# A change to a kernel

A Trainium2 kernel in raw Bass. Each change is traced through the code before it is run; then its result is given, and at the end why.

## The inputs

From the reference program:

~~~python
kernel_name = 'mk_xattn_ffn_d1_seqx_r8_18c863'
~~~

The reference program's inputs, by name, type and shape:

~~~text
x: float32 [8, 128, 512]
ctx_4096: float32 [8, 128, 512]
mask_1x1xSxS2_bk0: bool [1, 1, 128, 128]
L0_xattn_Wq: float32 [512, 4096]
L0_xattn_Wk: float32 [512, 1024]
L0_xattn_Wv: float32 [512, 1024]
L0_xattn_Wo: float32 [4096, 512]
L0_ffn_w1: float32 [1376, 512]
L0_ffn_w2: float32 [1376, 512]
L0_ffn_w3: float32 [512, 1376]
~~~

## The kernel

This version passes the check below. Parts that the changes do not touch are left out, as marked.

~~~python
import numpy as np
import concourse.bass as bass
import concourse.mybir as mybir
B, S, D = 8, 128, 512
TOK = B * S
KT = D // 128
NKV, G, DH = 8, 4, 128
NQ = NKV * G
HID = 1376
# ... lines 10 to 16 stand in the diff
EPS = 1e-5
# ... lines 18 to 21 left out
def nf4_constants():
# ... lines 23 to 25 left out
    for i in range(15):
        d = np.float32(code[i + 1] - code[i])
        for c in (d, np.nextafter(d, np.float32(9)), np.nextafter(d, np.float32(-9))):
            if np.float32(code[i] + c) == code[i + 1]:
                steps.append(float(c))
# ... lines 31 to 37 stand in the diff
    BOUNDS, STEPS = nf4_constants()
    ctx = ExitStack()
    with ctx:
        def sem(name):
            return ctx.enter_context(nc.semaphore(name))
        def sb(name, shape, dt=f32, where=ctx):
            return where.enter_context(nc.sbuf_tensor(name, shape, dt))
        y = sb("y", [128, B, D])
# ... lines 46 to 53 stand in the diff
        bnd = sb("bnd", [128, 15])
        mv = sb("mv", [128, B, 2])
        veps = sb("veps", [128, B])
        half_neg = sb("half_neg", [128, B])
        guess = sb("guess", [128, B])
        corr = sb("corr", [128, B])
        rstd = sb("rstd", [128, B])
# ... lines 61 to 69 stand in the diff
        with ExitStack() as start:
            early = sb("early", [128, 8, 512], f32, start)
        with ExitStack() as down:
            w3h = sb("w3h", [128, HT, D], f32r, down)
        xh = sb("xh", [128, KT, TOK], f32r)
        xl = sb("xl", [128, KT, TOK], f32r)
        with ExitStack() as ffn:
            hh = sb("hh", [128, HT, TOK], f32r, ffn)
            hl = sb("hl", [128, HT, TOK], f32r, ffn)
            with ExitStack() as down:
                w3l = sb("w3l", [128, HT, D], f32r, down)
# ... lines 81 to 85 left out
        vcur = sb("vcur", [128, B, DH + 1])
# ... lines 87 to 92 stand in the diff
        wqh = sb("wqh", [128, G, KT, 128], f32r)
        wql = sb("wql", [128, G, KT, 128], f32r)
# ... lines 95 to 123 left out
        ks_d = nc.dram_tensor("ks_scratch", (NKV, 2, 128, 512), f32, kind="Internal").ap()
# ... lines 125 to 137 stand in the diff
        piece_hi, piece_lo, piece_lo_dve = sem("piece_hi"), sem("piece_lo"), sem("piece_lo_dve")
        k_out = [sem(f"k_out{i}") for i in range(8)]
        v_out = [sem(f"v_out{i}") for i in range(4)]
        k_in = [sem("k_in0"), sem("k_in1")]
        v_in = [sem("v_in0"), sem("v_in1")]
        nf_in, nf_max, nf_norm, nf_above = sem("nf_in"), sem("nf_max"), sem("nf_norm"), sem("nf_above")
        nf_acc, nf_scaled, nf_out = sem("nf_acc"), sem("nf_scaled"), sem("nf_out")
# ... lines 145 to 147 left out
        proj_done, cs_done, roped = sem("proj_done"), sem("cs_done"), sem("roped")
        swapped = [sem("swapped0"), sem("swapped1")]
        vproj_done, v_copied = sem("vproj_done"), sem("v_copied")
        logits_done, tanh_done, exp_done, weights_done = (sem("logits_done"), sem("tanh_done"), sem("exp_done"),
                                                          sem("weights_done"))
# ... lines 153 to 159 stand in the diff
        down_done, final_done, stored = sem("down_done"), sem("final_done"), sem("stored")
        block = ctx.enter_context(nc.Block())
        def wait(eng, what, value):
            if not isinstance(value, int) or value > 0:
                eng.wait_ge(what, value)
        NSTEP = NKV * B
        NUNIT = NKV * 2 * G
# ... lines 167 to 169 left out
        NK = 16
# ... lines 171 to 173 left out
        def nf_bufs(c):
            if c == 0:
                return nfv, nfa
            if c > NKV:
# ... lines 178 to 184 stand in the diff
            if n <= WO0:
                early_pool = len([m for m in range(n) if m in FIRST_POOL])
                wait(eng, piece_lo, early_pool)
# ... lines 188 to 205 left out
        STAGED = 20
        UNITS = [(0, 0), (1, 0), (0, 1), (1, 1)] + [(t, half) for t in range(2, HT) for half in range(2)]
# ... lines 208 to 211 left out
        def first_query(v):
# ... lines 213 to 238 stand in the diff
        def _(sp):
            def piece(n, src, slot):
# ... lines 241 to 253 left out
            def nf_load(c):
                if c == 1:
                    sp.wait_ge(nf_above, 15)
                else:
                    sp.wait_ge(nf_out, nf_stored(c - 2))
# ... lines 259 to 275 stand in the diff
                part = products(ru, slot)
                sp.dma_start(sw[0:64, slot, :], part[64:128, 1, :]).then_inc(swapped[slot], 16)
                sp.dma_start(sw[64:128, slot, :], part[0:64, 1, :]).then_inc(swapped[slot], 16)
# ... lines 279 to 292 left out
            sp.dma_start(mt8[:, :], mask_t).then_inc(mask_in, 16)
            for n in range(5, 16):
                first_piece(n)
# ... lines 296 to 309 stand in the diff
                if v == 8:
                    for i in range(8):
                        wait(sp, k_out[i], 32)
# ... lines 313 to 330 left out
            def head(kv):
                last = kv == NKV - 1
                for b in range(B):
# ... lines 334 to 338 left out
                    if b == 4 and not last:
                        wait(sp, av_done, j)
                        sp.dma_start(vcur[:, 0:4, 0:DH], vs_d[kv + 1, 0]).then_inc(v_in[0], 16)
                    query_swap(j + AHEAD)
# ... lines 343 to 365 stand in the diff
            sp.dma_start(vcur[:, 4:8, 0:DH], vs_d[0, 1]).then_inc(v_in[1], 16)
# ... lines 367 to 401 stand in the diff
                wait(sp, final_done, i + 1)
                sp.dma_start(out_d[b], y[:, b, :]).then_inc(stored, 16)
            wait(sp, stored, 16 * B)
        @block.tensor
        def _(pe):
# ... lines 407 to 413 left out
            def transpose4(out, src, p=128):
                for i in range(4):
                    last = nc.tensor.transpose(out[0:p, i * 128:(i + 1) * 128], src(i), tab[:, 2, :])
                return last
# ... lines 418 to 428 left out
            def out_unit(j):
                kv, b = j // B, j % B
                if b == 0:
                    split(pe, 8 * kv + 32)
                pe.wait_ge(at_lo, j + 1)
                wait(pe, y_done, j - 1)
                o, slot = prj2[j % 2][:, :], j % 4
                wh, wl = woh[kv % 2], wol[kv % 2]
                for g in range(G):
                    ah, al = ath[:, slot, g * 128:(g + 1) * 128], atl[:, slot, g * 128:(g + 1) * 128]
# ... lines 439 to 442 left out
            def first_transposes(i):
                pe.wait_ge(xn_done, i + 1)
                wait(pe, xt_lo, i)
                if i == 0:
# ... lines 447 to 452 stand in the diff
            for u in range(NK):
                half, kv = u // 8, u % 8
                wait(pe, cs_done, u - 1)
# ... lines 456 to 478 left out
                if u == 1:
                    pe.wait_ge(masks, 1)
                    pe.wait_ge(consts, 1)
                    nc.tensor.matmul(trp[:, 0:S], ones[:, :], maskf[:, :], start=True, stop=True)\
# ... lines 483 to 488 stand in the diff
                    pe.wait_ge(roped, NK + 8 * kv + 4 * h + 4)
                    pe.wait_ge(k_in[h], 16 * kv + 16)
                wait(pe, weights_done, j)
                nc.tensor.matmul(lgp[:, :], kcur[:, h, s * 128:(s + 1) * 128],
                                 qT[:, h, :, s * 128:(s + 1) * 128], start=True, stop=True).then_inc(logits_done, 1)
            for v in range(16):
# ... lines 495 to 497 left out
                wait(pe, v_copied, v - 1)
                bs = slice(b * 128, (b + 1) * 128)
                three(prj2[v % 2][:, :], [(cth[:, k, bs], ctl[:, k, bs], wch[c][:, k, :], wcl[c][:, k, :])
# ... lines 501 to 506 stand in the diff
                    if v == 15:
# ... lines 508 to 520 left out
            def head(kv):
                last = kv == NKV - 1
                for b in range(B):
# ... lines 524 to 529 left out
                    if j + 3 < NSTEP:
# ... lines 531 to 560 stand in the diff
                    pe.wait_ge(xt_lo, B + b - 1)
# ... lines 562 to 568 left out
            def hidden(n, w):
                t, half = UNITS[n]
                cs = slice(half * 512, (half + 1) * 512)
                if w == 0:
                    pe.wait_ge(wt_lo, 2 * t + 2)
                    if n in (0, 2):
                        pe.wait_ge(xt_lo, B + 4 * (half + 1))
                    wait(pe, h_done, n - 1)
                return three((prj, prj2)[w][n % 2][:, :],
# ... lines 578 to 584 stand in the diff
            pe.wait_ge(y_done, NSTEP - 1)
            hidden(0, 1).then_inc(gate_done, 1)
            hidden(1, 0)
            token_transposes(6)
# ... lines 589 to 609 stand in the diff
                p = 128 if n < HT - 1 else HLAST
                ah, al = hh[0:p, n, b * 128:(b + 1) * 128], hl[0:p, n, b * 128:(b + 1) * 128]
                nc.tensor.matmul(o, ah, w3h[0:p, n, :], start=n == 0, stop=False)
                nc.tensor.matmul(o, ah, w3l[0:p, n, :], start=False, stop=False)
# ... lines 614 to 620 stand in the diff
                for b in (0, 2, 4, 5, 1, 3, 6):
                    if n == 0 and b == 1:
# ... lines 623 to 635 stand in the diff
            last.then_inc(down_done, 1)
        @block.scalar
        def _(act):
# ... lines 639 to 673 left out
            def first_token_hi(i):
                act.wait_ge(xt_done, i + 1)
                nc.scalar.activation(xh[:, :, i * 128:(i + 1) * 128],
                                     trp[:, :].rearrange("p (k t) -> p k t", k=KT), ACT.Copy).then_inc(xt_hi, 1)
            def key_swap(u):
                act.wait_ge(proj_done, u + 1)
# ... lines 680 to 689 stand in the diff
                    act.dma_start(y[:, :, :], x_d.rearrange("b s d -> s b d")).then_inc(x_in, 16)
                if u == 4:
                    act.dma_start(nfv[:, :], nf_d[:, 0:CH]).then_inc(nf_in, 16)
# ... lines 693 to 697 left out
            for v in range(16):
                act.wait_ge(vproj_done, v + 1)
                wait(act, v_out[v % 4], 16 * (v // 4))
# ... lines 701 to 706 stand in the diff
                    nf_above_bound(0, i)
# ... lines 708 to 722 left out
            def head(kv):
                last = kv == NKV - 1
                for b in range(B):
# ... lines 726 to 734 left out
                    if j + 2 < 8 * NKV - 8:
# ... lines 736 to 741 stand in the diff
                        weight_hi(2)
                    if last and b in (4, 6):
                        token_hi(b - 4)
                        token_hi(b - 3)
# ... lines 746 to 756 stand in the diff
                                     xt_bank(b).rearrange("p (k t) -> p k t", k=KT), ACT.Copy).then_inc(xt_hi, 1)
# ... lines 758 to 761 left out
            def hidden_hi(n):
                t, half = UNITS[n]
                act.wait_ge(h_done, n + 1)
                nc.scalar.activation(hh[:, t, half * 512:(half + 1) * 512], hf[:, n % 2, :], ACT.Copy).then_inc(h_hi, 1)
# ... lines 766 to 776 stand in the diff
            weights(1)
# ... lines 778 to 807 left out
        @block.vector
# ... lines 809 to 829 stand in the diff
                if i == 0:
# ... lines 831 to 919 left out
            for u in range(NK):
# ... lines 921 to 932 left out
                if u in (4, 5, 6):
                    for b in range(2 * u - 8, 2 * u - 6):
# ... lines 935 to 940 stand in the diff
                    normalise(0, nrm)
# ... lines 942 to 944 left out
            def mask(j):
                dve.wait_ge(exp_done, j + 1)
                wait(dve, av_done, j - 1)
                nc.vector.tensor_tensor(eb[:, j % 2, :].rearrange("p (g t) -> p g t", g=G),
# ... lines 949 to 955 stand in the diff
                if 1 <= v < 5:
# ... lines 957 to 968 stand in the diff
                    .then_inc(y_done, 1)
# ... lines 970 to 973 left out
            def head(kv):
                last = kv == NKV - 1
                for b in range(B):
# ... lines 977 to 983 left out
                    nc.vector.tensor_tensor(atl[:, j % 4, :], trp[:, :], as_f32(ath[:, j % 4, :]),
                                            ALU.subtract).then_inc(at_lo, 1)
                    if j + 1 < NSTEP:
                        sums(j + 1)
# ... lines 988 to 995 stand in the diff
                    if u < NUNIT:
                        rope_parts(NK + u, u % 2, csq[:, :, :])
# ... lines 998 to 1020 left out
                    if last and b == 6:
                        dve.wait_ge(y_done, NSTEP - 2)
                        ln_moments(3, range(4, 6))
# ... lines 1024 to 1030 stand in the diff
            rope_parts(NK + AHEAD - 1, (AHEAD - 1) % 2, csq[:, :, :])
            mask(2)
# ... lines 1033 to 1049 left out
            def w3_low(n):
                m = 2 * HT + n
                p = 128 if n < HT - 1 else HLAST
                dve.wait_ge(wt_hi, m + 1)
                if n < 2:
# ... lines 1055 to 1063 stand in the diff
                if n == 1:
# ... lines 1065 to 1071 left out
                    w3_low(n - 2 * HT + 2)
# ... lines 1073 to 1080 stand in the diff
                w3_low(n)
                for c, i in nf_adds(NSTEP + 2 * HT + n - 2):
# ... lines 1083 to 1088 left out
        def _(pool):
# ... lines 1090 to 1107 left out
            def first_low(n):
                pool.wait_ge(piece_hi, n + 1)
                hi, lo = parts(n)
                nc.gpsimd.tensor_tensor(lo, source(n)[0], hi.bitcast(f32), ALU.subtract).then_inc(piece_lo, 1)
            def power(k, tokens):
# ... lines 1113 to 1128 stand in the diff
                    pool.wait_ge(k_out[u - 8], 16)
# ... lines 1130 to 1160 left out
            def head(kv):
# ... lines 1162 to 1168 stand in the diff
                    if j + 2 < 8 * NKV - 8:
                        weight_low(34 + j)
                    if j + AHEAD < NUNIT:
                        query_rope(j + AHEAD)
                    if last and b in (2, 4, 6):
                        power(b // 2, range(b - 2, b))
            for kv in range(NKV):
                head(kv)
            power(4, range(6, B))
            for n, (t, half) in enumerate(UNITS):
                cs = slice(half * 512, (half + 1) * 512)
# ... lines 1180 to 1186 stand in the diff
            nf_rescale(NKV + 3)
def kernel(x, ctx_4096, mask_1x1xSxS2_bk0, L0_xattn_Wq, L0_xattn_Wk, L0_xattn_Wv, L0_xattn_Wo,
# ... lines 1189 to 1194 left out
    wk = np.asarray(L0_xattn_Wk).reshape(KT, 128, NKV, 128).transpose(2, 1, 0, 3).reshape(8, 128, 512)
    wv = np.asarray(L0_xattn_Wv).reshape(KT, 128, 2, 512).transpose(2, 0, 1, 3).reshape(8, 128, 512)
# ... lines 1197 to 1217 stand in the diff
    build(nc, *args, out)
    r = run_bass_kernel_spmd(nc, [arrays], core_ids=[0])
    return r.results[0]["out"]
~~~

## The check

Each version is built for the chip and then run in the instruction-level simulator with its race detector on. The run must end, and the outputs must be finite and agree with the reference within bounds. A version can fail by a data race, a semaphore race, a deadlock, NaN or inf, wrong values, a read of memory that it has not written, or a refusal by the build. The simulator fills memory that was never written with NaN and refuses most reads of bytes that still belong to an earlier tile.

## Change 1, to the kernel above

~~~diff
--- before.py
+++ after.py
@@ -10,7 +10,6 @@
 HT = -(-HID // 128)
 HLAST = HID - 128 * (HT - 1)
 BLK = 64
-W3_RUNS = [[(0, 5), (21, 27)], [(5, 11), (27, 32)], [(11, 16), (32, 38)], [(16, 21), (38, 43)]]
 NFW = 11 * D
 CH = 22 * BLK
 MULT, CAP = 0.08838834764831845, 30.0
@@ -31,7 +30,7 @@
                 break
     assert len(steps) == 15
     return [float(b) for b in bounds], steps
-def build(nc, x_d, ctx_t, wk_d, wv_d, wq_d, wo_d, nf_d, mask_t, table_d, out_d):
+def build(nc, x_d, ctx_t, wk_d, wv_d, wq_d, wo_d, nf_d, nat_d, mask_t, table_d, out_d):
     from contextlib import ExitStack
     f32, f32r, u8 = mybir.dt.float32, mybir.dt.float32r, mybir.dt.uint8
     ALU, ACT, AX = mybir.AluOpType, mybir.ActivationFunctionType, mybir.AxisListType
@@ -46,8 +45,6 @@
         tab = sb("tab", [128, 3, 128])
         mt8 = sb("mt8", [128, S], u8)
         maskf = sb("maskf", [128, S])
-        nomask = sb("nomask", [128, S])
-        keep = sb("keep", [128, S])
         csq = sb("csq", [128, 2, S])
         ones = sb("ones", [128, 128])
         stat = sb("stat", [128, B, 6])
@@ -61,9 +58,12 @@
         nfv = sb("nfv", [128, CH])
         nfa = sb("nfa", [128, CH])
         nfp = sb("nfp", [128, 2, CH], u8)
-        nfm = sb("nfm", [128, 2, CH // BLK])
+        nat = sb("nat", [128, CH])
+        scl = sb("scl", [128, CH])
         nfg = sb("nfg", [128, CH // BLK])
-        nfr = sb("nfr", [128, CH // BLK])
+        tops = sb("tops", [128, 2, CH // BLK])
+        tops3 = sb("tops3", [128, 2, 4 * CH // BLK])
+        rows = sb("rows", [128, 2, 128])
         stage = sb("stage", [128, 4, 512])
         nrm = sb("nrm", [128, 2, D])
         rs = sb("rs", [128, 4])
@@ -87,6 +87,7 @@
         sb("vcur_end", [128, 120])
         sw = sb("sw", [128, 2, 512])
         eb = sb("eb", [128, 2, 512])
+        nomask, keep = eb[:, 0, 0:S], eb[:, 0, S:2 * S]
         qT = sb("qT", [128, 2, G, 512])
         with ExitStack() as ffn:
             nfw = sb("nfw", [128, CH], f32, ffn)
@@ -125,13 +126,14 @@
         vs_d = nc.dram_tensor("vs_scratch", (NKV, 2, 128, B // 2, DH), f32, kind="Internal").ap()
         dq12 = nc.dram_tensor("dq12_scratch", (128, 2 * NFW), f32, kind="Internal").ap()
         dq3 = nc.dram_tensor("dq3_scratch", (128, NFW), f32, kind="Internal").ap()
+        tops_d = nc.dram_tensor("tops_scratch", (8, 4 * CH // BLK // 2, 128), f32, kind="Internal").ap()
+        tops3_d = nc.dram_tensor("tops3_scratch", (2, 4, 4 * CH // 128, 128), f32, kind="Internal").ap()
         prjs = ctx.enter_context(nc.psum_tensor("prjs", [128, 2, 512], f32))
         bank = [ctx.enter_context(nc.psum_tensor(f"bank{i}", [128, 512], f32)) for i in range(3)]
         avp = ctx.enter_context(nc.psum_tensor("avp", [128, 2, 512], f32))
         trp = ctx.enter_context(nc.psum_tensor("trp", [128, 512], f32))
         prj, prj2, lgp = [prjs[:, 0, :], prjs[:, 1, :]], [bank[0], bank[1]], bank[2]
         key_pair = [prjs, avp]
-        trg = [lgp, trp]
         tab_in, mask_in, x_in = sem("tab_in"), sem("mask_in"), sem("x_in")
         piece_in = [sem(f"piece_in{i}") for i in range(4)]
         early_in = [sem(f"early_in{i}") for i in range(8)]
@@ -153,7 +155,9 @@
         av_done, recip_done, an_done = sem("av_done"), sem("recip_done"), sem("an_done")
         at_done, at_hi, at_lo = sem("at_done"), sem("at_hi"), sem("at_lo")
         out_done, y_done = sem("out_done"), sem("y_done")
-        wt_done, wt_hi, wt_lo = sem("wt_done"), sem("wt_hi"), sem("wt_lo")
+        wt_hi, wt_lo = sem("wt_hi"), sem("wt_lo")
+        nat_in, nf_turned, rows_done, rows_out, scale_in = (sem("nat_in"), sem("nf_turned"), sem("rows_done"),
+                                                            sem("rows_out"), sem("scale_in"))
         gate_done, silu_done, h_done, h_hi, h_lo = (sem("gate_done"), sem("silu_done"), sem("h_done"), sem("h_hi"),
                                                     sem("h_lo"))
         mask_step, key_swapped = sem("mask_step"), sem("key_swapped")
@@ -178,7 +182,15 @@
                 return [(nfw, nfa), (nfv, nfy), (nfa, nfv)][c - NKV - 1]
             return NF_BUF[(2 * c - 4) % 3], NF_BUF[(2 * c - 3) % 3]
         def nf_stored(c):
-            return 32 + 16 * c if c <= NKV else 32 * (c - NKV) + 32 + 16 * NKV
+            return 16 * (c + 1)
+        SCALES = [(1, 0), (0, 0), (1, 1)] + [x for c in range(2, 12) for x in ((1, c), (0, c - 1))] + [(0, 11)]
+        def scale_value(which, c):
+            upto = SCALES[:SCALES.index((which, c)) + 1]
+            return sum(32 if n < 8 else 64 for _, n in upto)
+        ADDS = [(c, i) for c in range(1, 12) for i in range(15)]
+        STREAM = [x for n, add in enumerate(ADDS)
+                  for x in ([(n // 9 + 2, None)] if n % 9 == 0 and n < 90 else []) + [add]]
+        LOOP_ITEMS = STREAM.index((9, 0))
         def products(ru, slot):
             return (cs_start if ru < NK + AHEAD else cs_loop)[:, slot, :, :]
         def split(eng, n):
@@ -213,26 +225,25 @@
             return {7: 0, 9: 1, 11: 2, 12: 3, 13: 4, 14: 5, 15: 6}.get(v)
         def nf_before(slot):
             if slot <= NSTEP:
-                return 122 * min(max(0, slot - 1), 55) // 55
+                return LOOP_ITEMS * min(max(0, slot - 1), 55) // 55
             if slot <= NSTEP + 2 * HT:
-                return 122 + 43 * min(max(slot - NSTEP - 2, 0), 20) // 20
-            return min(165 + max(0, 3 * (slot - NSTEP - 2 * HT) - 1), 16 * 11)
+                return LOOP_ITEMS + 34 * min(max(slot - NSTEP - 2, 0), 20) // 20
+            return min(LOOP_ITEMS + 34 + max(0, 3 * (slot - NSTEP - 2 * HT) - 1), len(STREAM))
+        def nf_items(slot):
+            return STREAM[nf_before(slot):nf_before(slot + 1)] if slot >= 0 else []
         def nf_adds(slot):
-            at = range(nf_before(slot), nf_before(slot + 1))
-            return [(1 + p // 16, p % 16 - p % 16 // 11) for p in at if p % 16 != 10]
-        def nf_prepares(slot):
-            return [c for c in range(2, 12) if nf_before(slot) <= 16 * c - 22 < nf_before(slot + 1)]
+            return [(c, i) for c, i in nf_items(slot) if i is not None]
+        def nf_tops(slot):
+            return [c for c, i in nf_items(slot) if i is None]
+        def nf_norms(slot):
+            return [c + 1 for c, i in nf_items(slot) if i == 9 and c < 11]
         def nf_finished(slot):
-            return [c for c in range(1, 12) if nf_before(slot) < 16 * c <= nf_before(slot + 1)]
+            return [c for c, i in nf_items(slot) if i == 14]
         def nf_signs(slot):
             return nf_adds(slot + 1)
         def nf_mask(c, i):
             n = 15 * c + i
             return nfp[:, n % 2, :] if c == 0 else (nfq if c <= NKV else nfz)[:, n % 5, :]
-        def wt_bank(n):
-            return prj[n % 2] if n < 2 else trg[n % 2]
-        def w3_bank(n):
-            return lgp if n == 1 else trp
         def xt_bank(b):
             return prj[b % 2][:, :] if b < 4 else avp[:, b % 2, :]
         @block.sync
@@ -259,17 +270,61 @@
                 sp.dma_start(nf_bufs(c)[0][:, :], nf_d[:, c * CH:(c + 1) * CH]).then_inc(nf_in, 16)
             def nf_store(c):
                 sp.wait_ge(nf_scaled, c + 1)
-                acc = nf_bufs(c)[1]
-                if 1 <= c <= NKV:
-                    at = (c - 1) % 2 * NFW + (c - 1) // 2 * CH
-                    sp.dma_start(dq12[:, at:at + CH], acc[:, :]).then_inc(nf_out, 16)
+                to = dq3[:, (c - 8) * CH:(c - 7) * CH] if c >= 8 else dq12[:, c % 2 * NFW + c // 2 * CH:
+                                                                           c % 2 * NFW + c // 2 * CH + CH]
+                sp.dma_start(to, nf_bufs(c)[1][:, :]).then_inc(nf_out, 16)
+            def nat_load(k):
+                wait(sp, nf_max, 3 * k - 2)
+                sp.dma_start(nat[:, :], nat_d[:, k * CH:(k + 1) * CH]).then_inc(nat_in, 16)
+            def rows_store(k):
+                sp.wait_ge(rows_done, k + 1)
+                if k < 8:
+                    sp.dma_start(tops_d[k], rows[0:44, 0, :]).then_inc(rows_out, 16)
                     return
-                at = 0
-                for lo, hi in W3_RUNS[max(0, c - NKV)]:
-                    sp.dma_start(dq3[:, 0:4 * HID].rearrange("p (a e) -> p a e", a=2)[:, :, lo * BLK:hi * BLK],
-                                 acc[:, :].rearrange("p (a e) -> p a e", a=2)[:, :, at * BLK:(at + hi - lo) * BLK])\
-                        .then_inc(nf_out, 16)
-                    at += hi - lo
+                for which in range(2):
+                    for part in range(4):
+                        to = tops3_d[which, part].rearrange("(n q a) r -> q a n r", q=2, a=2)
+                        for q, first in enumerate((part // 2, 21 + (part + 1) // 2)):
+                            for a in range(2):
+                                at = 44 * a + first
+                                sp.dma_start(to[q, a], rows[at:at + 21:2, which, :]).then_inc(rows_out, 16)
+            def scale_load(which, c):
+                if which == 0:
+                    sp.wait_ge(nf_norm, min(c + 2, 12) if c > 0 else 1)
+                    if c == 11:
+                        sp.wait_ge(nf_scaled, c)
+                else:
+                    wait(sp, nf_norm, c)
+                    wait(sp, nf_scaled, c - 1 if c > 1 else c)
+                if c < 8:
+                    sp.wait_ge(rows_out, 16 * (c + 1))
+                    for half in range(2):
+                        at = 22 * which + 11 * half
+                        sp.dma_start(scl[64 * half:64 * half + 64, :],
+                                     tops_d[c, at:at + 11, :].rearrange("r h -> (r h)").partition_broadcast(64))\
+                            .then_inc(scale_in, 16)
+                    return
+                sp.wait_ge(rows_out, 16 * 8 + 16 * 32)
+                for part in range(4):
+                    units = tops3_d[which, part, 11 * (c - 8):11 * (c - 7), :]
+                    sp.dma_start(scl[32 * part:32 * part + 32, :],
+                                 units.rearrange("u r -> (u r)").partition_broadcast(32)).then_inc(scale_in, 16)
+            def nf_transfers(slot):
+                for c in nf_norms(slot - 2):
+                    scale_load(0, c - 1)
+                for c in nf_finished(slot - 1):
+                    nf_store(c)
+                for c in nf_finished(slot - 2):
+                    if c + 2 < 12 and c + 2 != NKV + 1:
+                        nf_load(c + 2)
+                    if c + 2 < 12:
+                        scale_load(1, c + 2)
+                for k in nf_tops(slot - 2):
+                    if k < 8 or k == 11:
+                        rows_store(min(k, 8))
+                for k in nf_tops(slot - 1):
+                    if k < 11:
+                        nat_load(k + 1)
             def swap(ru, slot):
                 sp.wait_ge(cs_done, ru + 1)
                 wait(sp, roped, ru - 1)
@@ -296,14 +351,28 @@
             for u in range(NK):
                 if u > 0:
                     k_store(u - 1)
+                if u == 3:
+                    nat_load(0)
+                if u == 11:
+                    rows_store(0)
+                    nat_load(1)
+                if u == 12:
+                    scale_load(1, 0)
                 for n in {4: (16,), 5: (17,), 6: (18,), 7: (19,), 13: (20,), 14: (21,), 15: (22,)}.get(u, ()):
                     first_piece(n)
             k_store(NK - 1)
             for n in range(23, 28):
                 first_piece(n)
             for v in range(16):
+                if v == 7:
+                    scale_load(0, 0)
+                if v == 13:
+                    rows_store(1)
+                    nat_load(2)
                 if v == 14:
                     nf_load(1)
+                if v == 15:
+                    scale_load(1, 1)
                 if v == 5:
                     for n in range(28, 32):
                         piece(n, wo_d[n - WO0], n % 4)
@@ -343,23 +412,21 @@
                     if b in (1, 5) and not last:
                         wait(sp, logits_done, j + 3)
                         sp.dma_start(kcur[:, b // 4, :], ks_d[kv + 1, b // 4]).then_inc(k_in[b // 4], 16)
-                    for c in nf_finished(j - 1):
-                        nf_store(c)
-                    for c in nf_finished(j - 2):
-                        if c < NKV - 1:
-                            nf_load(c + 2)
+                    nf_transfers(j)
                     if j == 1:
                         nf_load(2)
+                    if j == 4:
+                        scale_load(1, 2)
                     if last and b == 1:
                         sp.wait_ge(proj_done, NK + NUNIT)
                         nf_load(NKV + 1)
-                        sp.wait_ge(nf_out, nf_stored(2))
+                        sp.wait_ge(nf_out, nf_stored(NKV - 1))
                         for n in range(4):
                             weights_in(n)
             def weights_in(n):
                 if n < 4:
                     split(sp, 8 * NKV + 24)
-                wait(sp, wt_done, n - 3)
+                wait(sp, wt_lo, n - 3)
                 col = (n % 2) * NFW + (n // 2) * D
                 sp.dma_start(stage[:, n % 4, :], dq12[:, col:col + D]).then_inc(piece_in[n % 4], 16)
             sp.dma_start(kcur[:, 1, :], ks_d[0, 1]).then_inc(k_in[1], 16)
@@ -367,35 +434,31 @@
             nf_store(0)
             for kv in range(NKV):
                 head(kv)
-            w3v = dq3[:, 0:4 * HID].rearrange("p (i h) -> p i h", i=4)
             def w3_in(n):
                 m = 2 * HT + n
-                cols = 128 if n < HT - 1 else HLAST
-                if n in (2, 5, 8):
-                    sp.wait_ge(nf_out, nf_stored(NKV + 1 + n // 3))
-                wait(sp, wt_done, m - 3)
-                sp.dma_start(stage[:, m % 4, :].rearrange("p (i h) -> p i h", i=4)[:, :, 0:cols],
-                             w3v[:, :, n * 128:n * 128 + cols]).then_inc(piece_in[m % 4], 16)
+                sp.wait_ge(nf_out, nf_stored(8 + ((n + 1) * D - 1) // CH))
+                wait(sp, wt_lo, m - 3)
+                sp.dma_start(stage[:, m % 4, :], dq3[:, n * D:(n + 1) * D]).then_inc(piece_in[m % 4], 16)
             for n in range(4, 6):
                 weights_in(n)
             for n in range(2 * HT):
                 if n % 2 == 0 and n + 6 < 2 * HT:
                     last_column = (n // 2 + 4) * D - 1
-                    sp.wait_ge(nf_out, nf_stored(2 * (last_column // CH) + 2))
+                    sp.wait_ge(nf_out, nf_stored(2 * (last_column // CH) + 1))
                     weights_in(n + 6)
                     weights_in(n + 7)
+                for c in nf_norms(NSTEP + n - 1):
+                    scale_load(0, c - 1)
                 for c in nf_finished(NSTEP + n - 1):
-                    if c < NKV + 2:
-                        nf_store(c)
+                    nf_store(c)
+                    if c < 11:
+                        scale_load(*((1, c + 2) if c < 10 else (0, 11)))
                 for c in nf_finished(NSTEP + n - 2):
-                    if c < NKV + 2:
+                    if c < 10:
                         nf_load(c + 2)
-            for n in range(4):
+            for n in range(8):
                 w3_in(n)
-            nf_store(NKV + 2)
-            for n in range(4, 8):
-                w3_in(n)
-            nf_store(NKV + 3)
+            nf_store(11)
             for n in range(8, HT):
                 w3_in(n)
             for i, b in enumerate((0, 2, 4, 5, 1, 3, 6, 7)):
@@ -447,6 +510,16 @@
                     pe.wait_ge(masks, 2)
                     pe.wait_ge(tab_in, 16)
                 transpose4(trp, lambda k: nrm[:, i % 2, k * 128:(k + 1) * 128]).then_inc(xt_done, 1)
+            def turn_tops(k):
+                pe.wait_ge(nf_max, 3 * k + 3 if k < 8 else 36)
+                wait(pe, rows_done, k)
+                if k < 8:
+                    out = lgp[0:44, 0:128] if k < 2 else avp[0:44, 0, 384:512]
+                    last = nc.tensor.transpose(out, tops[:, :, :].rearrange("p w b -> p (w b)"), tab[:, 2, :])
+                else:
+                    for w in range(2):
+                        last = nc.tensor.transpose(avp[0:88, w, 384:512], tops3[:, w, :], tab[:, 2, :])
+                last.then_inc(nf_turned, 1)
             pe.wait_ge(consts, 2)
             for i in range(2):
                 nc.tensor.matmul(lgp[:, 0:448], ones[:, :], vcur[:, 0:4, 0:112], start=True, stop=True)
@@ -483,6 +556,8 @@
                         .then_inc(mask_count, 1)
                 if u >= 11:
                     first_transposes(u - 11)
+                if u == 9:
+                    turn_tops(0)
             def logits(j):
                 kv, h, s = j // B, j % B // 4, j % 4
                 if s == 0:
@@ -501,6 +576,8 @@
                                           for k in range(KT)]).then_inc(vproj_done, 1)
                 if v < 3:
                     first_transposes(5 + v)
+                if v == 11:
+                    turn_tops(1)
                 u = first_query(v)
                 if u is not None:
                     pe.wait_ge(xt_lo, 8)
@@ -531,30 +608,18 @@
                         logits(j + 3)
                     if j + AHEAD < NUNIT:
                         q_unit(j + AHEAD)
-                    if last and b in (2, 3):
-                        weight_transposes(b - 2)
-                    if last and b == 5:
-                        weight_transposes(2)
+                    for k in nf_tops(j - 1):
+                        if k < 8 or k == 11:
+                            turn_tops(min(k, 8))
                     if last and b in (4, 6):
                         token_transposes(b - 4)
                         token_transposes(b - 3)
                     if j + 1 < NSTEP:
                         out_unit(j)
-            def weight_transposes(n):
-                pe.wait_ge(piece_in[n % 4], 16 * (STAGED + n // 4 + 1))
-                if n < 2:
-                    pe.wait_ge(cs_done, NK + NUNIT)
-                elif n == 2:
-                    pe.wait_ge(weights_done, NKV * B)
-                elif n == 3:
-                    pe.wait_ge(at_lo, NKV * B)
-                else:
-                    pe.wait_ge(wt_lo, n - 1)
-                transpose4(wt_bank(n), lambda k: stage[:, n % 4, k * 128:(k + 1) * 128]).then_inc(wt_done, 1)
             def token_transposes(b):
                 pe.wait_ge(xn_done, B + b + 1)
                 if b < 2:
-                    pe.wait_ge(wt_lo, b + 1)
+                    pe.wait_ge(cs_done, NK + NUNIT)
                 elif b == 4:
                     pe.wait_ge(an_done, NKV * B)
                 if b in (2, 3, 6, 7):
@@ -578,7 +643,6 @@
                              [(wgh[:, t % 2, w, k, :], wgl[:, t % 2, w, k, :], xh[:, k, cs], xl[:, k, cs])
                               for k in range(KT)])
             hidden(0, 0)
-            weight_transposes(3)
             out_unit(NSTEP - 1)
             token_transposes(4)
             token_transposes(5)
@@ -589,21 +653,7 @@
             token_transposes(7)
             pe.wait_ge(y_done, NSTEP)
             hidden(1, 1).then_inc(gate_done, 1)
-            weight_transposes(4)
-            weight_transposes(5)
-            def w3_transposes(n):
-                m = 2 * HT + n
-                p = 128 if n < HT - 1 else HLAST
-                pe.wait_ge(piece_in[m % 4], 16 * (STAGED + m // 4 + 1))
-                wait(pe, wt_lo, m if n > 2 else m - 1)
-                transpose4(w3_bank(n), lambda i: stage[:, m % 4, i * 128:i * 128 + p], p).then_inc(wt_done, 1)
             for n in range(2, len(UNITS)):
-                t, half = UNITS[n]
-                if n > 3 and half == 0 and t < HT - 1:
-                    weight_transposes(2 * t + 2)
-                    weight_transposes(2 * t + 3)
-                if n == 2 * HT - 1:
-                    w3_transposes(0)
                 hidden(n, 0)
                 hidden(n, 1).then_inc(gate_done, 1)
             def down(b, n, o):
@@ -614,7 +664,6 @@
                 return nc.tensor.matmul(o, al, w3h[0:p, n, :], start=False, stop=n == HT - 1)
             outs = [prj[0][:, :], prj[1][:, :], prj2[0][:, :], prj2[1][:, :], avp[:, 0, :], avp[:, 1, :],
                     lgp[:, :]]
-            w3_transposes(1)
             for n in range(HT):
                 pe.wait_ge(wt_lo, 2 * HT + n + 1)
                 pe.wait_ge(h_lo, units_of(n))
@@ -623,13 +672,9 @@
                         pe.wait_ge(silu_done, 2 * HT)
                     if n == 0 and b == 3:
                         pe.wait_ge(h_done, 2 * HT)
-                    if n == 0 and b == 6:
-                        pe.wait_ge(wt_lo, 2 * HT + 2)
                     last = down(b, n, outs[b])
                     if n == HT - 1:
                         last.then_inc(down_done, 1)
-                if n < HT - 2:
-                    w3_transposes(n + 2)
             pe.wait_ge(final_done, 1)
             for n in range(HT):
                 last = down(B - 1, n, outs[0])
@@ -680,10 +725,21 @@
                 pair = key_pair[u % 2]
                 nc.scalar.activation(pair[0:64, 1, :], pair[64:128, 0, :], ACT.Copy)
                 nc.scalar.activation(pair[64:128, 1, :], pair[0:64, 0, :], ACT.Copy).then_inc(key_swapped, 1)
+            def tops_rows(k):
+                act.wait_ge(nf_turned, k + 1)
+                wait(act, rows_out, 16 * k)
+                if k < 8:
+                    src = lgp[0:44, 0:128] if k < 2 else avp[0:44, 0, 384:512]
+                    op = nc.scalar.activation(rows[0:44, 0, :], src, ACT.Copy)
+                else:
+                    op = nc.scalar.activation(rows[0:88, :, :], avp[0:88, :, 384:512], ACT.Copy)
+                op.then_inc(rows_done, 1)
             for n in range(7):
                 first_hi(n)
             for u in range(NK):
                 key_swap(u)
+                if u == 10:
+                    tops_rows(0)
                 for n in {0: (7, 8), 1: (9, 10), 2: (11, 12), 3: (13, 14), 4: (15,)}.get(u, ()):
                     first_hi(n)
                 if u == 0:
@@ -701,6 +757,8 @@
                 nc.scalar.activation(vst[:, v % 4, :], prj2[v % 2][:, :], ACT.Copy).then_inc(v_copied, 1)
                 if v < 3:
                     first_token_hi(5 + v)
+                if v == 12:
+                    tops_rows(1)
                 for n in {0: (22, 23), 1: (24,), 2: (25, 26), 3: (27,)}.get(v, ()):
                     first_hi(n)
                 for i in nf_values(v + 1):
@@ -736,6 +794,9 @@
                         high(34 + j)
                     if j + 1 < NSTEP:
                         values(j + 1)
+                    for k in nf_tops(j - 1):
+                        if k < 8 or k == 11:
+                            tops_rows(min(k, 8))
                     if last and b in (2, 3):
                         weight_hi(b - 2)
                     if last and b == 5:
@@ -746,11 +807,13 @@
                     for c, i in signs[1:]:
                         nf_above_bound(c, i)
             def weight_hi(n):
-                act.wait_ge(wt_done, n + 1)
+                if n == 0:
+                    act.wait_ge(roped, NK + NUNIT)
+                act.wait_ge(piece_in[n % 4], 16 * (STAGED + n // 4 + 1))
                 if n >= 4:
                     act.wait_ge(gate_done, units_of(n // 2 - 2))
                 nc.scalar.activation(wgh[:, n // 2 % 2, n % 2, :, :],
-                                     wt_bank(n)[:, :].rearrange("p (k h) -> p k h", k=KT), ACT.Copy).then_inc(wt_hi, 1)
+                                     stage[:, n % 4, :].rearrange("p (k h) -> p k h", k=KT), ACT.Copy).then_inc(wt_hi, 1)
             def token_hi(b):
                 act.wait_ge(xt_done, B + b + 1)
                 nc.scalar.activation(xh[:, :, b * 128:(b + 1) * 128],
@@ -766,11 +829,11 @@
             def down_hi(n):
                 m = 2 * HT + n
                 p = 128 if n < HT - 1 else HLAST
-                act.wait_ge(wt_done, m + 1)
+                act.wait_ge(piece_in[m % 4], 16 * (STAGED + m // 4 + 1))
                 if n < 2:
                     act.wait_ge(gate_done, 2 * HT - 1 + n)
-                nc.scalar.activation(w3h[0:p, n, :].rearrange("h (a r q) -> h a q r", a=2, q=2),
-                                     w3_bank(n)[0:p, :].rearrange("h (a q r) -> h a q r", a=2, q=2), ACT.Copy)\
+                nc.scalar.activation(w3h[0:p, n, :].rearrange("h (a r q) -> h q a r", a=2, q=2),
+                                     stage[0:p, m % 4, :].rearrange("h (q a r) -> h q a r", a=2, q=2), ACT.Copy)\
                     .then_inc(wt_hi, 1)
             weights(0)
             high(33)
@@ -809,21 +872,22 @@
         def _(dve):
             def as_f32(ap):
                 return ap.bitcast(f32)
-            def blocks(ap):
-                return ap.rearrange("p (b e) -> p b e", e=BLK)
-            def spread(ap):
-                return ap.rearrange("p (b o) -> p b o", o=1).to_broadcast([128, CH // BLK, BLK])
-            def nf_prepare(c):
-                dve.wait_ge(nf_in, 16 * c + 16)
-                wait(dve, nf_scaled, c - 1)
-                wait(dve, nf_norm, c)
-                top = nfm[:, c % 2, :]
-                nc.vector.tensor_reduce(top, blocks(nf_bufs(c)[0][:, :]), axis=AX.X, op=ALU.max,
-                                        apply_absolute_value=True).then_inc(nf_max, 1)
-                dve.wait_ge(nf_max, 3 * c + 1)
+            def nf_top(k):
+                dve.wait_ge(nat_in, 16 * k + 16)
+                if k < 8:
+                    wait(dve, nf_turned, k)
+                    top, inverse = tops[:, 0, :], tops[:, 1, :]
+                    out = top.rearrange("p (half j) -> p j half", half=2)
+                    src = nat[:, :].rearrange("p (j half e) -> p j half e", half=2, e=BLK)
+                else:
+                    at = slice(22 * (k - 8), 22 * (k - 7))
+                    top, inverse = tops3[:, 0, at], tops3[:, 1, at]
+                    out, src = top, nat[:, :].rearrange("p (b e) -> p b e", e=BLK)
+                nc.vector.tensor_reduce(out, src, axis=AX.X, op=ALU.max, apply_absolute_value=True).then_inc(nf_max, 1)
+                dve.wait_ge(nf_max, 3 * k + 1)
                 nc.vector.scalar_tensor_tensor(nfg[:, :], top, 0.0, top, ALU.is_equal, ALU.add).then_inc(nf_max, 1)
-                dve.wait_ge(nf_max, 3 * c + 2)
-                nc.vector.reciprocal(nfr[:, :], nfg[:, :]).then_inc(nf_max, 1)
+                dve.wait_ge(nf_max, 3 * k + 2)
+                nc.vector.reciprocal(inverse, nfg[:, :]).then_inc(nf_max, 1)
             def nf_add(c, i):
                 n, acc = 15 * c + i, nf_bufs(c)[1]
                 dve.wait_ge(nf_above, n + 1)
@@ -935,6 +999,8 @@
                         nc.vector.bn_stats(stat[:, b, :], y[:, b, :])
                 if u == 7:
                     ln_moments(0, range(B), 6)
+                if u == 8:
+                    nf_top(0)
                 if u == 9:
                     ln_rstd(0, range(B))
                 if u == 10:
@@ -949,7 +1015,6 @@
                                         lgp[:, :].rearrange("p (g t) -> p g t", g=G),
                                         maskf[:, :].rearrange("p (o t) -> p o t", o=1).to_broadcast([128, G, S]),
                                         ALU.mult).then_inc(weights_done, 1)
-            nf_prepare(0)
             for v in range(16):
                 if v < 3:
                     token(5 + v)
@@ -957,12 +1022,13 @@
                     first_low(19 + 2 * v)
                 for i in nf_values(v):
                     nf_add(0, i)
+                if v == 10:
+                    nf_top(1)
                 if v == 15:
                     mask(0)
                 u = first_query(v)
                 if u is not None:
                     rope_parts(NK + u, u % 2, csq[:, :, :])
-            nf_prepare(1)
             def add_out(unit):
                 dve.wait_ge(out_done, unit + 1)
                 nc.vector.tensor_tensor(y[:, unit % 8, :], prj2[unit % 2][:, :], y[:, unit % 8, :], ALU.add)\
@@ -988,8 +1054,8 @@
                     between = max(1, len(adds) - 1)
                     for c, i in adds[1 - last:between]:
                         nf_add(c, i)
-                    for c in nf_prepares(j):
-                        nf_prepare(c)
+                    for k in nf_tops(j):
+                        nf_top(k)
                     if j + 3 < NSTEP:
                         mask(j + 3)
                     u = j + AHEAD
@@ -1024,7 +1090,7 @@
             def weight_lo(n):
                 dve.wait_ge(wt_hi, n + 1)
                 nc.vector.tensor_tensor(wgl[:, n // 2 % 2, n % 2, :, :],
-                                        wt_bank(n)[:, :].rearrange("p (k h) -> p k h", k=KT),
+                                        stage[:, n % 4, :].rearrange("p (k h) -> p k h", k=KT),
                                         as_f32(wgh[:, n // 2 % 2, n % 2, :, :]), ALU.subtract).then_inc(wt_lo, 1)
             mask(1)
             sums(0)
@@ -1055,9 +1121,9 @@
                     dve.wait_ge(h_done, 2 * HT - 1 + n)
                 if n == 2:
                     dve.wait_ge(h_lo, 2 * HT)
-                nc.vector.tensor_tensor(w3l[0:p, n, :].rearrange("h (a r q) -> h a q r", a=2, q=2),
-                                        w3_bank(n)[0:p, :].rearrange("h (a q r) -> h a q r", a=2, q=2),
-                                        as_f32(w3h[0:p, n, :]).rearrange("h (a r q) -> h a q r", a=2, q=2),
+                nc.vector.tensor_tensor(w3l[0:p, n, :].rearrange("h (a r q) -> h q a r", a=2, q=2),
+                                        stage[0:p, m % 4, :].rearrange("h (q a r) -> h q a r", a=2, q=2),
+                                        as_f32(w3h[0:p, n, :]).rearrange("h (a r q) -> h q a r", a=2, q=2),
                                         ALU.subtract).then_inc(wt_lo, 1)
             for n in range(len(UNITS)):
                 t, half = UNITS[n]
@@ -1073,8 +1139,6 @@
                 if n == 2:
                     weight_lo(4)
                     weight_lo(5)
-                for c in nf_prepares(NSTEP + n):
-                    nf_prepare(c)
                 for c, i in nf_adds(NSTEP + n):
                     nf_add(c, i)
             for n in range(2, HT):
@@ -1113,16 +1177,16 @@
                 pool.wait_ge(ln_var, k + 1)
                 bs = slice(tokens[0], tokens[-1] + 1)
                 nc.gpsimd.tensor_tensor(guess[:, bs], veps[:, bs], half_neg[:, bs], ALU.pow).then_inc(ln_guess, 1)
-            def nf_blocks(buf, by):
-                blocks = buf[:, :].rearrange("p (b e) -> p b e", e=BLK)
-                return nc.gpsimd.tensor_tensor(blocks, blocks, by.rearrange("p (b o) -> p b o", o=1)
-                                               .to_broadcast([128, CH // BLK, BLK]), ALU.mult)
+            def nf_scale(buf):
+                return nc.gpsimd.tensor_tensor(buf[:, :], buf[:, :], scl[:, :], ALU.mult)
             def nf_normalise(c):
-                pool.wait_ge(nf_max, 3 * c + 3)
-                nf_blocks(nf_bufs(c)[0], nfr[:, :]).then_inc(nf_norm, 1)
+                pool.wait_ge(nf_in, 16 * c + 16)
+                pool.wait_ge(scale_in, scale_value(1, c))
+                nf_scale(nf_bufs(c)[0]).then_inc(nf_norm, 1)
             def nf_rescale(c):
                 pool.wait_ge(nf_acc, 15 * c + 15)
-                nf_blocks(nf_bufs(c)[1], nfm[:, c % 2, :]).then_inc(nf_scaled, 1)
+                pool.wait_ge(scale_in, scale_value(0, c))
+                nf_scale(nf_bufs(c)[1]).then_inc(nf_scaled, 1)
             first_low(6)
             for u in range(NK):
                 if u >= 8:
@@ -1162,7 +1226,7 @@
                 last = kv == NKV - 1
                 for b in range(B):
                     j = 8 * kv + b
-                    for c in nf_prepares(j - 1):
+                    for c in nf_norms(j - 1):
                         nf_normalise(c)
                     for c in nf_finished(j - 1):
                         nf_rescale(c)
@@ -1180,7 +1244,7 @@
                 pool.wait_ge(h_hi, n + 1)
                 nc.gpsimd.tensor_tensor(hl[:, t, cs], hf[:, n % 2, :], hh[:, t, cs].bitcast(f32), ALU.subtract)\
                     .then_inc(h_lo, 1)
-                for c in nf_prepares(NSTEP + n):
+                for c in nf_norms(NSTEP + n):
                     nf_normalise(c)
                 for c in nf_finished(NSTEP + n):
                     nf_rescale(c)
@@ -1197,21 +1261,22 @@
     wq = np.asarray(L0_xattn_Wq).reshape(KT, 128, NQ, 128).transpose(2, 1, 0, 3).reshape(NQ, 128, 512)
     wo = np.asarray(L0_xattn_Wo).reshape(NQ, 128, D)
     w1, w2, w3 = (np.asarray(w) for w in (L0_ffn_w1, L0_ffn_w2, L0_ffn_w3))
-    parts = [np.pad(w, ((0, HT * 128 - HID), (0, 0))).reshape(HT, 128, D).transpose(1, 0, 2).reshape(128, NFW)
-             for w in (w1, w2)]
+    w12 = [np.pad(w, ((0, HT * 128 - HID), (0, 0))).reshape(HT, 128, KT, 128) for w in (w1, w2)]
+    by_unit = [w.transpose(3, 0, 2, 1).reshape(128, NFW) for w in w12]
+    by_hid = [w.transpose(1, 0, 2, 3).reshape(128, NFW) for w in w12]
+    third = np.pad(w3, ((0, 0), (0, HT * 128 - HID))).reshape(2, 128, 2, HT, 128).transpose(4, 3, 2, 0, 1)
     by_row = np.pad(w3.reshape(2, 128, 43, BLK).transpose(1, 0, 2, 3), ((0, 0), (0, 0), (0, 1), (0, 0)))
-    cols = [[b for lo, hi in runs for b in range(lo, hi)] for runs in W3_RUNS]
-    third = [by_row[:, :, (c + [43])[:11]].reshape(128, CH) for c in cols]
-    quarters = [w[:, q * CH:(q + 1) * CH] for q in range(4) for w in parts]
-    nf = np.concatenate([third[0]] + quarters + third[1:], axis=1)
+    def in_turn(ws, last):
+        return np.concatenate([w[:, q * CH:(q + 1) * CH] for q in range(4) for w in ws] + [last.reshape(128, NFW)], axis=1)
+    nf, nat = in_turn(by_unit, third), in_turn(by_hid, by_row)
     mask = f(np.asarray(mask_1x1xSxS2_bk0)[0, 0].T)
     inv = (np.float32(1.0) / np.float32(10000.0) ** (np.arange(0, DH, 2, dtype=np.float32) / np.float32(DH))).astype(np.float32)
     phase = np.tile(np.arange(S, dtype=np.float32)[None, :] * inv[:, None], (2, 1)).astype(np.float32)
     sign = np.where(np.arange(DH) < DH // 2, 1.0, -1.0)[:, None]
     table = np.stack([np.cos(phase), sign * np.sin(phase), np.eye(128)], axis=1).astype(np.float32)
-    nc = bacc.Bacc("TRN2", target_bir_lowering=False, num_devices=1)
+    nc = bacc.Bacc("TRN2", target_bir_lowering=False, num_devices=1, dynamic_dma_scratch_size=4096)
     arrays = {"x_in": f(x), "ctx_pieces": f(ct), "wk_pieces": f(wk), "wv_pieces": f(wv), "wq_pieces": f(wq),
-              "wo_pieces": f(wo), "nf_chunks": f(nf), "mask_t": mask, "tables": table}
+              "wo_pieces": f(wo), "nf_chunks": f(nf), "nf_natural": f(nat), "mask_t": mask, "tables": table}
     args = [nc.dram_tensor(name, a.shape, mybir.dt.from_np(a.dtype), kind="ExternalInput").ap()
             for name, a in arrays.items()]
     out = nc.dram_tensor("out", (B, S, D), mybir.dt.float32, kind="ExternalOutput").ap()
~~~

### Trace

1. Hunks in order.
- `W3_RUNS` goes; `build` gains `nat_d`.
- `nomask` and `keep` become views of `eb[:, 0, 0:256]`.
- `nfm` and `nfr` go; `nat`, `scl`, `tops`, `tops3`, `rows` come.
- DRAM scratch `tops_d` and `tops3_d` come; `trg` and `wt_done` go; `nat_in`, `nf_turned`, `rows_done`, `rows_out`, `scale_in` come.
- `nf_stored`, `SCALES`, `scale_value`, `STREAM`, `LOOP_ITEMS`, `nf_norms`, `nf_tops` re-time the dequantisation.
- SP: `nat_load`, `rows_store`, `scale_load`, `nf_transfers`; new `w3_in` waits.
- PE: weight transposes go; `turn_tops` writes `lgp` (k < 2), then `avp` columns 384:512.
- ACT: `tops_rows`; `weight_hi` and `down_hi` read `stage`.
- DVE: `nf_top` replaces `nf_prepare`; the low halves read `stage`.
- Pool: scaling by `scl`, waiting on `nf_in` and `scale_in`.
- Host: new layouts, and a DMA scratch size of 4096.

2. Space. Added per partition: 5632 + 5632 + 176 + 704 + 1024 = 13168 bytes. Removed: 512 + 512 + 176 + 88 = 1288. Net growth is 11880. The Trainium skill puts the descriptor carveout at 16 KiB per partition; if the parameter sets it to 4096, 12288 bytes come back. That covers the growth by 408 bytes.

3. Layout of w1 and w2. `by_hid` puts hid on partitions and (t, k, d) in columns, so 22 blocks are 11 units by 2 halves. `nf_top` stores them as half*11+j. The transpose gives 44 rows, and `at = 22 * which + 11 * half` reads 11*128 = 1408 values for 64 partitions. This matches `by_unit`, whose partition is d. Closed.

4. Layout of w3. The block is (q*1376 + 128t + p)//64. With part = p//32 that is 2t + part//2 for q = 0 and 21 + 2t + (part+1)//2 for q = 1, as in `first`. The slice `at:at+21:2` has 11 rows; its largest index is 44+23+20 = 87, inside `rows[0:88]`. The DMA count is 2*4*2*2 = 32, as in `16 * 8 + 16 * 32`. The q-outer order in `down_hi` matches `third`. Closed.

5. Is `nat` overwritten too early? `nat_load(k)` waits for `nf_max` 3k-2, which is the reduce of k-1. `tops` is rewritten after `nf_turned` k, and `rows` after `rows_out` 16k. Closed.

6. Does turn 0 run in time? SP loads at u=3, DVE reduces at u=8, PE turns at u=9, ACT copies at u=10, SP stores at u=11 and loads the scale at u=12. For turn 1, DVE is at v=10, PE at v=11, ACT at v=12 and SP at v=13. These waits point backwards. The placement of Pool's normalise 0, rescale 0 and normalise 1 is left out, so the `scale_load(1, 1)` wait for `nf_scaled` 1 cannot be fully checked.

7. Is the single `scl` safe? The order is (1,c), (0,c-1), (1,c+1). `scale_load(1,c)` waits for `nf_scaled` c-1, the rescale of c-2. `scale_load(0,c)` waits for `nf_norm` c+2, the normalise of c+1. No overwrite precedes its reader. The second wait does make SP depend on chunk c+1 being normalised, so the loads behind that need timing.

8. Timing of the stream. NSTEP is 64. Ten tops are inserted before adds 0, 9, ..., 81, so add (c,i) with n ≥ 81 has index n+10. (9,0) has n=120, so `LOOP_ITEMS` = 130. In the loop `nf_before(s)` = 130*min(s-1,55)//55.
First trip: slot 1 covers [0,2), the top of k=2. Middle trip: (1,9) has index 11 (tops 2 and 3 precede it), `nf_before(6)` = 11, so it falls in slot 6; Pool normalises 2 at j=7. Chunk 2 was loaded at j=1. No stall there.

9. Last trips. (8,9) has n = 7*15+9 = 114 and index 124. `nf_before(53)` = 130*52//55 = 122 and `nf_before(54)` = 130*53//55 = 125. So `nf_norms(53)` = [9]. Pool runs `for c in nf_norms(j - 1): nf_normalise(c)` at j=54, with c=9, and waits `pool.wait_ge(nf_in, 16 * c + 16)`, which is 160.

10. Who brings `nf_in` to 160? ACT loads chunk 0 at u=4. SP loads 1 at v=14 and 2 at j=1. Before j=57 `nf_transfers` loads c+2 for finished c = 1..6, giving chunks 3..8. That makes nine loads, 144. For c=7 the guard `c + 2 != NKV + 1` skips chunk 9, since NKV+1 = 9. Its load is the one under `if last and b == 1`, j = 57, after `proj_done`.

11. Can SP reach j=57? At j=55 it runs `nf_transfers(55)`, where `nf_norms(55 - 2)` = [9] calls `scale_load(0, 8)`. That executes `sp.wait_ge(nf_norm, min(c + 2, 12) if c > 0 else 1)`, so `nf_norm` ≥ 10. Normalises 0..8 give nine increments; the tenth is `nf_normalise(9)`. Pool holds it for `nf_in` 160, and SP issues that load only two slots later in its own order. SP at 55 waits for Pool at 54, which waits for SP at 57. Nothing printed breaks the cycle.

12. Was this already present? The removed schedule put 122 items in the loop, and `nf_prepares` for c=9 needed `nf_before(slot) <= 122 < nf_before(slot + 1)`. `nf_before` stays at 122 from slot 56 until about slot 66, so chunk 9 was normalised after the head loop, well past j=57. The new count of 130 includes (8,9), which moves that normalise ahead of its load.

13. PSUM. `turn_tops(k)` for k ≥ 2 writes `avp` bank 0, columns 384:512, partitions 0:44. The attention values also live in `avp`, and DVE and ACT appear to read them around `sums(j + 1)` and `values(j + 1)`. The skill's PSUM page says two engines on one bank × quadrant collide even at disjoint columns. The printed waits, `nf_max` and `rows_done`, do not order the turn after such reads. The bodies of `sums` and `values` and the matching PE lines are left out, so this stays possible but unproved.

14. Weighing. The layouts and the reuse of `nat`, `scl` and `rows` hold. The bank conflict in step 13 depends on lines not printed. The cycle in step 11 rests on printed arithmetic and waits and occurs on every schedule. The forecast is a deadlock near j=55, with SP on `nf_norm` 10 and Pool on `nf_in` 160.

Verdict before the run: it deadlocks (chance of passing: 4 in 100).

### Result

The version failed with a data race.

~~~text
PsumBankConflict: PSUM bank conflict (core 0): DVE READ(avp) and the earlier PE WRITE(avp) both use PSUM bank 5, partitions 0-31, and nothing orders them: the earlier instruction is PE instruction #612 and engine DVE is only synchronized with PE instructions through #598.
Prior Instruction I-1759 :  PE Matmult wait:S[rows_done]>=2 out=[dt.float32@avp_set+384:[[1024, 44], [1, 128]]] in=[dt.float32@tab_set+256:[[384, 128], [1, 128]], dt.float32@tops_set:[[44, 128], [1, 44]]] start_tensor_calc=True stop_tensor_calc=True is_transpose=True tile_size=(128, 64) tile_position=(0, 0)  update:S[nf_turned]++1
Current Instruction I-7187 : DVE Reciprocal wait:S[av_done]>=4 out=[dt.float32@rs_set:[[4, 128], [1, 4]]] in=[dt.float32@avp_set+128:[[1024, 128], [512, 2], [129, 2]]]  update:S[recip_done]++1
~~~

## Trying a fix

Step 13 found it: PE #612, waiting rows_done>=2, is turn 2 into bank 5; DVE's reciprocal, waiting av_done>=4, reads there. The turn must follow `an_done`, and later attention writes must follow ACT's copy. Step 11's cycle is mended too, by keeping (8,9) out of the head loop.

~~~diff
--- before.py
+++ after.py
@@ -191,5 +191,5 @@
         STREAM = [x for n, add in enumerate(ADDS)
                   for x in ([(n // 9 + 2, None)] if n % 9 == 0 and n < 90 else []) + [add]]
-        LOOP_ITEMS = STREAM.index((9, 0))
+        LOOP_ITEMS = STREAM.index((8, 9))
         def products(ru, slot):
             return (cs_start if ru < NK + AHEAD else cs_loop)[:, slot, :, :]
@@ -228,6 +228,6 @@
                 return LOOP_ITEMS * min(max(0, slot - 1), 55) // 55
             if slot <= NSTEP + 2 * HT:
-                return LOOP_ITEMS + 34 * min(max(slot - NSTEP - 2, 0), 20) // 20
-            return min(LOOP_ITEMS + 34 + max(0, 3 * (slot - NSTEP - 2 * HT) - 1), len(STREAM))
+                return LOOP_ITEMS + 40 * min(max(slot - NSTEP - 2, 0), 20) // 20
+            return min(LOOP_ITEMS + 40 + max(0, 3 * (slot - NSTEP - 2 * HT) - 1), len(STREAM))
         def nf_items(slot):
             return STREAM[nf_before(slot):nf_before(slot + 1)] if slot >= 0 else []
@@ -611,4 +611,5 @@
                     for k in nf_tops(j - 1):
                         if k < 8 or k == 11:
+                            pe.wait_ge(an_done, j + 2)
                             turn_tops(min(k, 8))
                     if last and b in (4, 6):
@@ -617,4 +618,7 @@
                     if j + 1 < NSTEP:
                         out_unit(j)
+                    for k in nf_tops(j - 1):
+                        if k < 8 or k == 11:
+                            pe.wait_ge(rows_done, min(k, 8) + 1)
             def token_transposes(b):
                 pe.wait_ge(xn_done, B + b + 1)
~~~

`an_done` j+2 likely covers both engines' reads of unit j+1; `rows_done` covers ACT's copy before unit j+2. With 124 + 40 items, chunk 9 is normalised at slot 66, after its load at j=57, and the tail still starts at 164. Chunk 8 now finishes at slot 68, before SP's scale load for chunk 10. No space is added. The left-out attention order and a further hidden fault are the main risks. Chance of passing: 72 in 100.

The patched version passed the check.

The pass confirms the patch as a whole (it was not run on a chip). The `an_done` and `rows_done` waits cure the bank conflict and keep the turn in `avp`. The lines that raise `an_done` and that write the attention values are left out, so that these two waits cover every access rests on the pass and not on printed code. They give up overlap of the turn with attention reads, and of ACT's copy with later PE work. The pacing hunk moves adds (8,9) to (8,14) behind the head loop. No run tested it alone and none reached the cycle. The pass shows that the patched version does not deadlock; that it would have done so without this hunk rests on the recount.

## Why change 1 failed

The deciding rule is on the Trainium skill's PSUM page: a TensorE write and a VectorE read in one bank × quadrant raise `PSUM_COLLISION`, even at disjoint columns, and the reader mostly gets wrong data. A chip would be harmed when the two overlap. Before the change no tops were turned on PE, and the weight transposes went to `prj`, `lgp` and `trp`. In the printed code `token_transposes` writes `avp` only for b ≥ 4, behind the head loop, and the first of those calls waits for the last `an_done`.

The trace in hindsight. Step 13 named the bank and the rule, then left it "possible but unproved", and step 14 ranked it below a cycle near j=55. The race comes at j=2, dozens of slots earlier. The printed code gave a strong hint: `token_transposes` writes `avp` for b ≥ 4 and guards it with `pe.wait_ge(an_done, NKV * B)`, while `turn_tops` waits on no attention semaphore. Running j=2 with `nf_before` would have placed it beside `sums(3)`. Step 13 also named only bank 0; the k=8 turn writes `avp[0:88, w, 384:512]` in both banks.

The cycle of steps 9 to 11 recounts correctly: 122, 125, index 124, nine loads giving 144. No run reached it. The patched version lacks it: its head loop ends before (8,9), so Pool normalises chunk 9 at slot 66, after SP's load at j=57.

To carry over. When a change puts a new PE write into spare columns of a PSUM bank that is already in use, find every read or write of that bank × quadrant by another engine and what orders each one against the new write, and rank faults by the first loop trip at which they occur.
